# A change to a kernel

A Trainium2 kernel in raw Bass. Each change is traced through the code before it is run; then its result is given, and at the end why.

## The inputs

From the reference program:

~~~python
kernel_name = 'mk_gps_d1_gnn_r32_48c606'
~~~

The reference program's inputs, by name, type and shape:

~~~text
x: float32 [3125, 256]
src: int32 [50000]
dst: int32 [50000]
L0_gnn_W: float32 [256, 256]
L0_gnn_b: float32 [256]
L0_gnn_a_src: float32 [1, 8, 32]
L0_gnn_a_trg: float32 [1, 8, 32]
L0_mix_w_qkv: float32 [768, 256, 5]
L0_mix_bn_gamma: float32 [768]
L0_mix_bn_beta: float32 [768]
L0_mix_w_dw: float32 [768, 1, 5]
L0_mix_w_pw: float32 [768, 32, 1]
L0_mix_w_res: float32 [256, 512, 1]
L0_mix_b_res: float32 [256]
L0_ffn_Wr: float32 [256, 8]
L0_ffn_br: float32 [8]
L0_ffn_W1: float32 [8, 256, 256]
L0_ffn_b1: float32 [8, 256]
L0_ffn_g1: float32 [8, 256]
L0_ffn_be1: float32 [8, 256]
L0_ffn_m1: float32 [8, 256]
L0_ffn_v1: float32 [8, 256]
L0_ffn_W2: float32 [8, 256, 256]
L0_ffn_b2: float32 [8, 256]
L0_ffn_g2: float32 [8, 256]
L0_ffn_be2: float32 [8, 256]
L0_ffn_m2: float32 [8, 256]
L0_ffn_v2: float32 [8, 256]
L0_ffn_Wo: float32 [8, 256, 256]
L0_ffn_bo: float32 [8, 256]
~~~

## The kernel

This version passes the check below. Parts that the changes do not touch are left out, as marked.

~~~python
import math
from contextlib import ExitStack
import numpy as np
import concourse.bass as bass
from concourse import mybir
F32 = mybir.dt.float32
F32R = mybir.dt.float32r
I32 = mybir.dt.int32
ALU = mybir.AluOpType
ACT = mybir.ActivationFunctionType
AX = mybir.AxisListType
P = 128
N = 3125
E = 50000
F = 256
KC = F // P
H = 8
DH = F // H
NT = -(-N // P)
LASTN = N - (NT - 1) * P
NPAD = NT * P
# ... lines 22 to 27 left out
HW = F + 2 * H
# ... lines 29 to 37 left out
EC = 8
EG = EC * P
NG = -(-E // EG)
LASTE = E - (NG - 1) * EG
# ... lines 42 to 44 left out
SLOTS = 4
GPT = 2
UNITS = 2
PASSES = (NT - 1) // UNITS
# ... lines 49 to 51 left out
assert GPT * (NT - 1) == NG - 1 and PASSES * UNITS == NT - 1 and SLOTS == GPT * UNITS
CREDIT = 2
MM_CREDIT = 3
SPLIT = 2
def plus(a, b):
    if isinstance(b, int) and b == 0:
        return a
    if isinstance(a, int) and a == 0:
        return b
    return a + b
def cut(start, size):
    return slice(start, start + size) if isinstance(start, int) else bass.ds(start, size)
class Chain:
# ... lines 65 to 73 left out
    def turn(self, i, per, start=0):
        self.base, self.n, self.per = plus(i * per, self.first - start * per), 0, per
# ... lines 76 to 83 left out
def program(nc, a, out):
    with ExitStack() as ctx:
        def sb(name, shape, dt=F32):
            return ctx.enter_context(nc.sbuf_tensor(name, shape, dt))
        def sem(name):
            return ctx.enter_context(nc.semaphore(name))
        table = nc.dram_tensor("projected_rows", [NPAD, HW], F32, kind="Internal").ap()
        ranges = nc.dram_tensor("group_ranges", [2 * NG], I32, kind="Internal").ap()
        firsts = nc.dram_tensor("group_firsts", [2 * NG], I32, kind="Internal").ap()
        bank = [ctx.enter_context(nc.psum_tensor(f"bank{i}", [P, 512], F32)) for i in range(8)]
        b_q, b_k, b_v, b_o, b_r, b_hte = bank[:6]
        b_seg = bank[6:8]
        with ExitStack() as late:
            def late_sb(name, columns_, dt=F32R):
                return late.enter_context(nc.sbuf_tensor(name, [P, columns_], dt))
            late_sb("under_mixed", 2 * NPAD, F32)
            frh_all = late_sb("frh", KC * NPAD)
            frl_all = late_sb("frl", KC * NPAD)
            ew_all = late_sb("ew", (NT + 1) * ACOLS)
            g_late = [late_sb(f"g_late{i}", EC * HW) for i in range(SLOTS)]
        FRH, FRL = (b[:, :].rearrange("p (k n) -> p k n", k=KC) for b in (frh_all, frl_all))
        ew = ew_all[:, 0:4 * 3 * KC * F].rearrange("p (i h m k f) -> p i h m k f", i=2, h=2, m=3, k=KC)
        Z = sb("Z", [P, MC, NPAD])
        zflat = Z[:, :, :].rearrange("p c n -> p (c n)")
        x_in = zflat[:, 4 * NPAD:4 * NPAD + NT * F].rearrange("p (t f) -> p t f", f=F)
        mixed = Z[:, 0:2, :].rearrange("p c (t n) -> p t c n", n=P)
        frows = sb("frows", [P, (NT + 1) * ACOLS])
        FR = frows[:, 0:KC * NPAD].rearrange("p (k n) -> p k n", k=KC)
        ACC = frows[:, :].rearrange("p (t f) -> p t f", f=ACOLS)
        G = [sb(f"G{i}", [P, EC, HW]) for i in range(SLOTS)]
        hst = sb("hst", [P, NT + 1, 2 * H])
        tt_all = sb("TT", [P, 2 * MC * P])
        TT = [tt_all[:, i * MC * P:(i + 1) * MC * P].rearrange("p (c n) -> p c n", c=MC) for i in range(2)]
        wqkv = tt_all[:, :].rearrange("p (k n) -> p k n", k=KC)
        ip = sb("ip", [P, MC + 1, P])
        ident = ip[:, 0, :]
        wres = sb("wres", [P, OC // P, F])
        acol = sb("acol", [P, 4])
        bcol = sb("bcol", [P, KC])
        mixvec = sb("mixvec", [P, 3, MC])
        bres = sb("bres", [P, F])
        ones = sb("ones", [P, P])
# ... lines 126 to 145 stand in the diff
        above = sb("above", [P, NG])
        target = sb("target", [P, NG])
        dcur = sb("dcur", [P, 2])
        xkey = sb("xkey", [P, EC])
        xtmp = sb("xtmp", [P, EC])
        dstb_all = sb("dstb", [P, 2 * EG], I32)
        dstb = [dstb_all[:, i * EG:(i + 1) * EG] for i in range(2)]
        hsel = [sb(f"hsel{i}", [P, H]) for i in range(2)]
        negt = [sb(f"negt{i}", [P, 1]) for i in range(2)]
        htmp = sb("htmp", [P, H])
        ohT = [sb(f"ohT{i}", [P, EG]) for i in range(2)]
        oh = [sb(f"oh{i}", [P, EC, P]) for i in range(2)]
# ... lines 158 to 164 stand in the diff
        exs = sb("exs", [P, NT, H])
        mx2 = sb("mx2", [P, 4])
        mxr = sb("mxr", [2, 1])
        negc = sb("negc", [P, 1])
        guard = sb("guard", [P, 1])
        stats = sb("stats", [P, NT, 6])
        mv = sb("mv", [P, NT, 2])
        bmv = sb("bmv", [P, MC, 2])
        baff = sb("baff", [P, 2, MC])
        nodes = sb("nodes", [P, 16, NT])
        U = [sb(f"U{i}", [P, 3, 512]) for i in range(2)]
        bstats = U[0][:, 0, 0:MC * (NB + 1) * 6].rearrange("p (c b s) -> p c b s", c=MC, s=6)
        oT = sb("oT", [P, 512])
        junk = sb("junk", [P, 512])
        fvec = U[0][:, 0, 0:10 * KC * NX].rearrange("p (v e) -> p v e", v=10)
        ftmp = U[0][:, 0, 160:160 + 2 * KC * NX].rearrange("p (v e) -> p v e", v=2)
        faff = U[0][:, 0, 192:192 + 4 * KC * NX].rearrange("p (v e) -> p v e", v=4)
        gate = U[0][:, 1, 0:NT * NX].rearrange("p (t e) -> p t e", e=NX)
        spill = [junk[:, :].bitcast(mybir.dt.bfloat16)[:, i * 512:(i + 1) * 512] for i in range(2)]
        wT = junk[:, :].rearrange("p (c n) -> p c n", c=KC)
        bcolb = oT[:, 0:256].rearrange("p (c m) -> p c m", c=KC)
        wpw = oT[:, 256:256 + MC * 32].rearrange("p (c o) -> p c o", c=MC)
        ablk = sb("ablk", [P, KC, 2 * H])
        sq3 = [sb(f"sq3{i}", [P, 3]) for i in range(2)]
        tiny = sb("tiny", [P, 12])
        epsr = [sb(f"epsr{i}", [P, 2]) for i in range(2)]
        lneps = sb("lneps", [P, 1])
        ksum = sb("ksum", [P, 16])
        aff = [sb(f"aff{i}", [P, 4, KC]) for i in range(2)]
        wr = sb("wr", [P, KC, NX])
        brb = sb("brb", [P, NX])
        gred = sb("gred", [P, NT])
        gflat = [G[i][:, :, :].rearrange("p c n -> p (c n)") for i in range(SLOTS)]
        xr = [gflat[i][:, 0:F] for i in range(SLOTS)]
        hr = [gflat[i][:, F:2 * F] for i in range(SLOTS)]
        yr = [gflat[i][:, 2 * F:3 * F] for i in range(SLOTS)]
        xs2 = [gflat[i][:, 3 * F:4 * F] for i in range(SLOTS)]
        fs2 = [gflat[i][:, 4 * F:5 * F].rearrange("p (k n) -> p k n", k=KC) for i in range(SLOTS)]
        HB = KC * BLK
        hid = [oh[i][:, :, :].rearrange("p c w -> p (c w)").rearrange("p (k n) -> p k n", k=KC) for i in range(2)]
        hidh, hidl = ([[g_late[2 * m + i][:, j * HB:(j + 1) * HB].rearrange("p (k n) -> p k n", k=KC) for i in range(2)]
                       for m in range(2)] for j in range(2))
        raw = [b[:, 0:3 * KC * F].rearrange("p (m k f) -> p m k f", m=3, k=KC) for b in (tt_all, dstb_all.bitcast(F32))]
        bo4 = ohT[0][:, 0:TPB * F]
        gT = junk[:, 0:2 * P]
        names = ("rstd f0 inv_f0 n2 n t0 t1 t2 fsq no2 rs nf2 ff scale").split()
        nd = {k: nodes[:, i, :] for i, k in enumerate(names)}
        s = {}
        for names_ in (
            "x_pad x_in weights edge_fill edges",
            "idn consts",
            "vchain achain gchain diff",
# ... lines 217 to 230 stand in the diff
            "self_done weighed with_mix asm_done x2_ready",
            "xs2_ready tr2_done fs2_ready frh_ready frl_ready",
            "lg_mm lg_done sm_in sm_out gates gt_tr gt_ready",
            "bo_clear bo_in bo_mm x2b",
            "ffn_v faff_in faff_out w_hi w_lo",
            "h1_mm h1_r h1_hi h1_lo h2_mm h2_r h2_hi h2_lo",
            "y_mm y_add out_done",
        ):
            s.update({k: sem(k) for k in names_.split()})
        x_part = [sem(f"x_part{i}") for i in range((NT - 1) // XT)]
        gath = [sem(f"gath{i}") for i in range(SLOTS)]
        tout = [sem(f"tout{i}") for i in range(2)]
        h_back = [sem(f"h_back{i}") for i in range(SLOTS)]
        x_back = [sem(f"x_back{i}") for i in range(SLOTS)]
        w_raw = [sem(f"w_raw{i}") for i in range(2)]
        dstl = [sem(f"dstl{i}") for i in range(2)]
        def outputs_of(step):
            for j in range(-(-columns(step) // P)):
                size = min(P, columns(step) - j * P)
                yield j, slice(j * P, j * P + size), bank[4 + 2 * (step % 2) + j // 2][0:size, (j % 2) * F:(j % 2 + 1) * F]
        block = ctx.enter_context(nc.Block())
        @block.sync
        def _(sp):
            nc.sync.sem_inc(tout[0], 16)
            nc.sync.sem_inc(tout[1], 16)
            sp.wait_ge(s["x_pad"], 1)
            full = (NT - 1) * P
# ... lines 258 to 260 left out
            for dst, src in (
                (wx[:, :, 0:F], a["W"].rearrange("(k p) n -> p k n", p=P)),
# ... lines 263 to 272 left out
            whole = (NG - 1) * EG
            sp.dma_start(dst_rows[0:NG - 1, :], a["dst"][0:whole].rearrange("(g e) -> g e", e=EG)).then_inc(s["edges"], 16)
            sp.dma_start(dst_rows[NG - 1:NG, 0:LASTE], a["dst"][whole:E][None, :]).then_inc(s["edges"], 16)
            sp.dma_start(dst_rows[NG - 1:NG, LASTE:EG], a["dst"][whole:whole + EG - LASTE][None, :]).then_inc(s["edges"], 16)
            rest, part = divmod(LASTE, P)
            for buf, lay, flat in ((src_l, "src_l", "src"), (dst_l, "dst_l", "dst")):
# ... lines 279 to 287 left out
            sp.dma_start(first_i, firsts[None, 0:NG].broadcast_to([P, NG])).then_inc(s["rng_in"], 16)
            sp.dma_start(firstm_i, firsts[None, NG:2 * NG].broadcast_to([P, NG])).then_inc(s["rng_in"], 16)
            def table_rows(t, slot):
                sp.wait_ge(s["hp_ready"], plus(t, 1 + CREDIT))
                sp.dma_start(table[cut(t * P, P), :], hp[slot][:, :]).then_inc(tout[slot], 16)
            with sp.Fori(0, NT // 2) as i:
# ... lines 294 to 296 left out
            def targets(g, slot, edges):
                sp.wait_ge(s["dstb_free"], plus(g, 1))
                sp.dma_start(dstb[slot][:, 0:edges], a["dst"][cut(g * EG, edges)][None, :].broadcast_to([P, edges])).then_inc(dstl[slot], 16)
            with sp.Fori(0, (NG - 1) // 2) as i:
                for j in range(2):
                    targets(i * 2 + j, j, EG)
            targets(NG - 1, 0, LASTE)
            sp.wait_ge(s["no2_ready"], CREDIT + NT)
            sp.wait_ge(s["o_tr"], CREDIT + NT)
# ... lines 306 to 314 left out
            sp.wait_ge(s["g_free"], SLOTS + NG)
            for again in (rows_again, x_again):
                with sp.Fori(0, NT // SLOTS) as i:
# ... lines 318 to 329 left out
                for j in range(TPB):
                    row = (q * TPB + j) * NX
                    sp.dma_start(bo4[row:row + NX, j * F:(j + 1) * F], a["bo"]).then_inc(s["bo_in"], 16)
            with sp.Fori(0, NX // 2 - 1) as i:
                for j in range(2):
                    sp.wait_ge(s["w_hi"], plus(i * 2, j + 1))
                    sp.wait_ge(s["w_lo"], plus(i * 2, j + 1))
                    weights(plus(i * 2, j + 2), j)
            full = (NX - 1) * STEPS
            for b in range(STEPS):
                sp.wait_ge(s["y_add"], full + b + 1 + CREDIT)
                for t in range(first_tile_of(b), first_tile_of(b) + STEP_TILES[b]):
                    rows = min(P, N - t * P)
                    sp.dma_start(out[t * P:t * P + rows, :].rearrange("n (c f) -> n c f", c=KC), mixed[0:rows, t]).then_inc(s["out_done"], 16)
            sp.wait_ge(s["out_done"], 16 * NT)
        @block.gpsimd
        def _(pool):
            g = nc.gpsimd
            chain = Chain(pool, s["gchain"])
            g.memset(x_in[:, NT - 1, :], 0.0).then_inc(s["x_pad"], 1)
            g.memset(src_l[:, NG - 1, :], 0).then_inc(s["edge_fill"], 1)
            g.memset(dst_l[:, NG - 1, :], PAD_DST).then_inc(s["edge_fill"], 1)
            g.memset(ones[:, :], 1.0).then_inc(s["consts"], 1)
            g.memset(ablk[:, :, :], 0.0).then_inc(s["consts"], 1)
            g.memset(ip[:, 1:MC + 1, :], 0.0).then_inc(s["consts"], 1)
            chain.link(g.memset(ident[:, :], 0.0))
            g.iota(row_i, pattern=[[1, P]], base=0, channel_multiplier=0).then_inc(s["consts"], 1)
# ... lines 357 to 399 stand in the diff
            def self_loop(t, slot, uses):
                pool.wait_ge(h_back[slot], uses)
                e = exs[:, cut(t, 1), :].rearrange("p a h -> p (a h)")
                g.tensor_tensor(yr[slot].rearrange("p (h d) -> p h d", h=H), hr[slot].rearrange("p (h d) -> p h d", h=H),
                                e[:, :, None].broadcast_to([P, H, DH]), ALU.mult).then_inc(s["gchain"], 1)
                pool.wait_ge(s["gchain"], plus(t, 2))
                acc = ACC[:, cut(t, 1), 0:F].rearrange("p a f -> p (a f)")
                g.tensor_tensor(acc, acc, yr[slot], ALU.add).then_inc(s["self_done"], 1)
            with pool.Fori(0, NT // SLOTS) as i:
                for j in range(SLOTS):
                    self_loop(plus(i * SLOTS, j), j, plus(i * 16, 16))
            self_loop(NT - 1, 0, NT // SLOTS * 16 + 16)
            g.memset(bo4, 0.0).then_inc(s["bo_clear"], 1)
        @block.scalar
        def _(act):
            A = nc.scalar
            A.sem_inc(s["z_copied"], 3)
            A.sem_inc(s["oT_ready"], 1)
            A.sem_inc(s["mixed_ready"], 1)
            A.sem_inc(s["nf2_ready"], CREDIT)
            A.sem_inc(s["h1_hi"], 1)
            A.sem_inc(s["h2_hi"], 1)
            A.sem_inc(s["h1_r"], CREDIT)
            A.sem_inc(s["h2_r"], CREDIT)
            A.sem_inc(s["u_evac"], 3)
            A.sem_inc(s["no2_ready"], CREDIT)
            act.wait_ge(s["rsq_in"], 1)
            A.activation(nd["t0"], nd["t1"], ACT.Sqrt).then_inc(s["rsq_out"], 1)
            act.wait_ge(s["rsq_in"], 2)
            A.activation(nd["n"], nd["n2"], ACT.Sqrt).then_inc(s["rsq_out"], 1)
            act.wait_ge(s["ln_in"], 1)
            A.activation(nd["t1"], nd["t0"], ACT.Ln).then_inc(s["ln_out"], 1)
            act.wait_ge(s["wa_mm"], 1)
            A.copy(wx[:, :, F:HW], b_r[:, 0:KC * 2 * H].rearrange("p (k h) -> p k h", k=KC)).then_inc(s["wx_ready"], 1)
# ... lines 434 to 442 stand in the diff
            features(NT - 1, 0)
            act.wait_ge(s["exs_in"], 1)
            A.activation(exs[:, :, :], exs[:, :, :], ACT.Exp, bias=negc[:, 0:1]).then_inc(s["exs_out"], 1)
            def z_copy(b, n):
                for c in range(MC):
                    act.wait_ge(s["z_mm"], plus(b * MC, c + 1))
                    A.copy(Z[:, c, cut(b * BLK, n)], bank[c % 3][:, 0:n]).then_inc(s["z_copied"], 1)
            with act.Fori(0, NB) as b:
                z_copy(b, BLK)
            z_copy(NB, P)
            act.wait_ge(s["rsq_in"], 3)
            A.activation(baff[:, 0, :], baff[:, 1, :], ACT.Sqrt).then_inc(s["rsq_out"], 1)
            act.wait_ge(s["baff_ready"], 1)
            def batch_norm(t, slot, free):
                if free is not None:
                    act.wait_ge(s["u_mm"], free)
                for c in range(MC):
                    ins = A.activation(TT[slot][:, c, :], Z[:, c, cut(t * P, P)], ACT.Relu,
                                       bias=baff[:, 1, c:c + 1], scale=baff[:, 0, c:c + 1])
                ins.then_inc(s["tt_ready"], 1)
            def squares(t, slot):
                act.wait_ge(s["o_tr"], plus(t, 1))
                act.wait_ge(s["no2_ready"], plus(t, 1))
                for m in range(3):
                    act.wait_ge(s["u_mm"], plus(t * 3, m + 2))
                    act.wait_ge(s["u_evac"], plus(t * 3, m + 2))
                    A.activation(U[slot][:, m, :], bank[m][:, :], ACT.Copy if m == 2 else ACT.Relu)
                    A.activation(spill[(slot * 3 + m) % 2], bank[m][:, :], ACT.Square, accum_out=sq3[slot][:, m:m + 1]).then_inc(s["u_evac"], 1)
# ... lines 471 to 478 left out
            def out_features(t, slot):
                act.wait_ge(s["o_ready"], plus(t, 1))
                A.activation(U[slot][:, 1, :], U[slot][:, 0, :], ACT.Square, accum_out=nd["no2"][:, cut(t, 1)]).then_inc(s["no2_ready"], 1)
                act.wait_ge(s["o_tr"], plus(t, 1 + CREDIT))
                act.wait_ge(s["r_mm"], plus(t, 1))
                A.copy(oT[:, :], b_o[:, :]).then_inc(s["oT_ready"], 1)
            def mixed_out(t):
                act.wait_ge(s["r_mm"], plus(t, 2))
                A.copy(mixed[:, cut(t, 1)].rearrange("p a c n -> p (a c) n"),
                       b_r[:, 0:F].rearrange("p (c n) -> p c n", c=KC)).then_inc(s["mixed_ready"], 1)
            def exponentials(g, slot, par):
                act.wait_ge(s["zl_ready"], plus(g, 1))
                A.activation(G[slot][:, :, F:F + H], zed[par][:, :, :], ACT.Exp, bias=negc[:, 0:1]).then_inc(s["exp_done"], 1)
            def targets(g, par, uses, edges):
                act.wait_ge(dstl[par], uses)
                act.wait_ge(s["win_ready"], plus(g, 1))
                A.activation(ohT[par][:, 0:edges], dstb[par][:, 0:edges], ACT.Abs, bias=negt[par][:, 0:1]).then_inc(s["diff"], 1)
                act.wait_ge(s["diff"], plus(g, 1))
                A.activation(ohT[par][:, 0:edges], ohT[par][:, 0:edges], ACT.Relu, scale=-1.0, bias=1.0).then_inc(s["ohT_ready"], 1)
            def unit(i, v, before=2, groups=GPT, last=False):
                t = plus(i * UNITS, v)
                g = t * GPT
                def next_targets(k):
                    final = isinstance(i, int) and i == PASSES - 1 and v == UNITS - 1
                    if final and k == 1:
                        return
                    targets(plus(g, k + 2), k, plus(i * 32, (GPT * v + k + 2) // 2 * 16 + 16), LASTE if final else EG)
# ... lines 506 to 513 left out
                if groups and not last:
                    next_targets(1)
                    exponentials(plus(g, 2), (GPT * v + 2) % SLOTS, 0)
                    batch_norm(plus(t, 1), 1 - v, plus(t * 3, 1) if not isinstance(t, int) or t else None)
# ... lines 518 to 522 left out
            targets(0, 0, 16, EG)
            targets(1, 1, 16, EG)
# ... lines 525 to 528 left out
            with act.Fori(1, PASSES - 1) as i:
                for v in range(UNITS):
                    unit(i, v)
            for v in range(UNITS):
                unit(PASSES - 1, v)
            unit(PASSES, 0, last=True)
            unit(PASSES, 1, groups=0)
# ... lines 536 to 543 left out
            with act.Fori(0, NT // TPB) as i:
# ... lines 545 to 555 left out
            def features2(t, slot):
# ... lines 557 to 559 left out
                src = bank[slot][:, 0:F].rearrange("p (k n) -> p k n", k=KC)
                A.copy(fs2[slot][:, :, :], src).then_inc(s["fs2_ready"], 1)
                A.copy(FRH[:, :, cut(t * P, P)], src).then_inc(s["frh_ready"], 1)
            with act.Fori(0, NT // SLOTS) as i:
# ... lines 564 to 569 left out
            A.copy(gT[:, 0:P], bank[4][:, 0:P])
            A.copy(gT[0:NT * NX - P, P:2 * P], bank[4][0:NT * NX - P, P:2 * P]).then_inc(s["gt_ready"], 1)
            def split_weights(e, slot, uses, free):
                act.wait_ge(w_raw[slot], uses)
                if free is not None:
                    act.wait_ge(s["y_mm"], free)
                A.copy(ew[:, slot, 0], raw[slot][:, :, :, :]).then_inc(s["w_hi"], 1)
            def hidden(n, s_, layer):
                cols, par = columns(s_), s_ % 2
                mm, done, hi, lo = (s[f"h{layer + 1}_{x}"] for x in ("mm", "r", "hi", "lo"))
                for m in range(KC):
# ... lines 581 to 585 left out
                    A.activation(hid[layer][:, m, 0:cols], bank[2 * layer + m][:, 0:cols], ACT.Relu, bias=norm[:, 2 * layer + 1, m:m + 1],
# ... lines 587 to 591 left out
                act.wait_ge(done, plus(n * KC, KC + CREDIT))
                A.copy(hidh[layer][par][:, :, 0:cols], hid[layer][:, :, 0:cols]).then_inc(hi, 1)
            def step(i, s_):
                if not (isinstance(i, int) and s_ >= 2 * STEPS - 1):
# ... lines 596 to 602 left out
            def steps(i, last):
                for s_ in range(1, 2 * STEPS + (not last)):
                    if s_ == SPLIT:
                        split_weights(plus(i * 2, 1), 1, plus(i * 48, 48), plus(i * (2 * STEPS), CREDIT))
                    if s_ == SPLIT + STEPS and not last:
                        split_weights(plus(i * 2, 2), 0, plus(i * 48, 96), plus(i * (2 * STEPS), STEPS + CREDIT))
                    step(i, s_)
            with act.Fori(0, NX // 2 - 1) as i:
# ... lines 611 to 613 left out
        def _(pe):
            T = nc.tensor
            T.sem_inc(s["tr_done"], CREDIT)
            T.sem_inc(s["seg_ready"], 1)
            T.sem_inc(s["r_mm"], 1)
            T.sem_inc(s["u_mm"], 1)
            T.sem_inc(s["proj_mm"], CREDIT)
            T.sem_inc(s["o_tr"], CREDIT)
            T.sem_inc(s["tr2_done"], SLOTS)
            T.sem_inc(s["lg_mm"], SLOTS)
            T.sem_inc(s["y_mm"], CREDIT)
            T.sem_inc(s["h1_mm"], MM_CREDIT)
            T.sem_inc(s["h2_mm"], MM_CREDIT)
            pe.wait_ge(s["wa_ready"], 2)
            for k in range(KC):
                for c in range(KC):
                    T.matmul(b_r[:, k * 2 * H:(k + 1) * 2 * H], wT[:, c, k * P:(k + 1) * P], ablk[:, c, :], start=(c == 0), stop=(c == KC - 1))
            for c in range(KC):
                ins = T.matmul(b_r[:, 64:64 + 2 * H], bcolb[:, c, :], ablk[:, c, :], start=(c == 0), stop=(c == KC - 1))
            ins.then_inc(s["wa_mm"], 1)
            pe.wait_ge(s["idn"], 1)
            def turn(t, slot):
                pe.wait_ge(s["xs_ready"], plus(t, 1))
                if not (isinstance(t, int) and t < 2):
                    pe.wait_ge(s["fs_ready"], plus(t, -1))
                for c in range(KC):
                    ins = T.transpose(bank[slot][:, c * P:(c + 1) * P], xs[slot][:, c * P:(c + 1) * P], ident[:, :])
                ins.then_inc(s["tr_done"], 1)
            def project(t, slot):
# ... lines 643 to 658 stand in the diff
            pe.wait_ge(s["cm_in"], 1)
# ... lines 660 to 666 stand in the diff
                    pe.wait_ge(s["z_copied"], plus(b * MC, c + 1))
                    for k in range(KC):
                        ins = T.matmul(bank[c % 3][:, 0:n], wqkv[:, k, c * P:(c + 1) * P], FR[:, k, cut(b * BLK, n)],
                                       start=(k == 0), stop=(k == KC - 1))
                    ins.then_inc(s["z_mm"], 1)
            with pe.Fori(0, NB) as b:
                channels(b, BLK)
            channels(NB, P)
            pe.wait_ge(s["z_copied"], 3 + (NB + 1) * MC)
            def u_rows(t, slot):
                pe.wait_ge(s["tt_ready"], plus(t, 1))
                for m in range(3):
                    pe.wait_ge(s["u_evac"], plus(t * 3, m + 1))
                    for h in range(2):
                        c = 2 * m + h
                        ins = T.matmul(bank[m][:, h * 256:(h + 1) * 256], TT[slot][:, c, :], ip[:, 0:c + 2:c + 1, :], start=True, stop=True)
                    ins.then_inc(s["u_mm"], 1)
            def out_features(t, slot):
                pe.wait_ge(s["o_ready"], plus(t, 1))
                pe.wait_ge(s["oT_ready"], plus(t, 1))
                for c in range(4):
                    ins = T.transpose(b_o[:, c * P:(c + 1) * P], U[slot][:, 0, c * P:(c + 1) * P], ident[:, :])
                ins.then_inc(s["o_tr"], 1)
            def mixed_out(t):
                pe.wait_ge(s["oT_ready"], plus(t, 2))
                pe.wait_ge(s["mixed_ready"], plus(t, 1))
                for c in range(4):
                    half, src = divmod(c, 2)
                    ins = T.matmul(b_r[:, 0:F], oT[:, c * P:(c + 1) * P], wres[:, 2 * src + half, :], start=(c == 0), stop=(c == 3))
# ... lines 696 to 700 left out
            def per_edge(par, first_col):
                for c in range(EC):
                    ins = T.matmul(b_hte[:, first_col + c * H:first_col + (c + 1) * H], ohT[par][:, c * P:(c + 1) * P], hsel[par][:, :],
                                   start=True, stop=True)
                return ins
            def targets(g, par):
                pe.wait_ge(s["ohT_ready"], plus(g, 1))
                if not (isinstance(g, int) and g == 0):
                    pe.wait_ge(s["zl_ready"], g)
                per_edge(par, 0).then_inc(s["hte_ready"], 1)
            def sums_of(slot, par):
                for c in range(EC):
                    ins = T.matmul(b_seg[par][:, 0:ACOLS], oh[par][:, c, :], G[slot][:, c, 0:ACOLS], start=(c == 0), stop=(c == EC - 1))
                return ins
            def more_targets(g, par):
                more = pe.value_load(tab[0:1, cut(g, 1), 1], min_val=0, max_val=NPAD // P)
                with pe.If(more > 0):
                    with pe.Fori(0, more) as w:
# ... lines 719 to 722 left out
            def more_sums(g, slot, par):
                more = pe.value_load(tab[0:1, cut(g, 1), 1], min_val=0, max_val=NPAD // P)
                with pe.If(more > 0):
                    with pe.Fori(0, more) as w:
# ... lines 727 to 730 left out
            def step(g, k, first=False, left=3):
# ... lines 732 to 739 left out
                pe.wait_ge(s["acc_done"], plus(g, 1))
                sums_of(k % SLOTS, par).then_inc(s["seg_ready"], 1)
            def unit(t, v, before=2, lefts=(3, 3)):
# ... lines 743 to 745 left out
                if lefts:
                    u_rows(t, v)
                    step(g, GPT * v, first=isinstance(t, int) and t == 0, left=lefts[0])
# ... lines 749 to 757 left out
            with pe.Fori(1, PASSES - 1) as i:
# ... lines 759 to 766 left out
            def turn2(t, slot):
                pe.wait_ge(s["xs2_ready"], plus(t, 1))
                if not (isinstance(t, int) and t < SLOTS):
                    pe.wait_ge(s["frh_ready"], plus(t, 1 - SLOTS))
                for c in range(KC):
                    ins = T.transpose(bank[slot][:, c * P:(c + 1) * P], xs2[slot][:, c * P:(c + 1) * P], ident[:, :])
                ins.then_inc(s["tr2_done"], 1)
            def scores(t, slot):
                pe.wait_ge(s["fs2_ready"], plus(t, 1))
                pe.wait_ge(s["lg_done"], plus(t, 1))
                for c in range(KC):
                    ins = T.matmul(bank[SLOTS + slot][:, 0:NX], fs2[slot][:, c, :], wr[:, c, :], start=(c == 0), stop=(c == KC - 1))
# ... lines 779 to 782 left out
            with pe.Fori(0, NT // SLOTS - 1) as i:
# ... lines 784 to 792 left out
            T.transpose(bank[4][:, 0:P], flat[:, 0:P], ident[:, :])
            T.transpose(bank[4][0:NT * NX - P, P:2 * P], flat[:, P:NT * NX], ident[:, :]).then_inc(s["gt_tr"], 1)
            pe.wait_ge(s["gt_ready"], 1)
            pe.wait_ge(s["bo_in"], 16 * (P // NX))
            for n, (t, tiles) in enumerate(PAIRS):
# ... lines 798 to 802 left out
                T.matmul(bank[4 + n % 4][:, 0:tiles * F], gT[row:row + rows, t * NX // P * P:(t * NX // P + 1) * P],
                         bo4[row:row + rows, c:c + tiles * F], start=True, stop=True).then_inc(s["bo_mm"], 1)
            def split_product(out_, lh, ll, rh, rl, k):
                T.matmul(out_, lh, rh, start=(k == 0), stop=False)
                T.matmul(out_, lh, rl, start=False, stop=False)
                return T.matmul(out_, ll, rh, start=False, stop=(k == KC - 1))
            def first(n, s_, e):
# ... lines 810 to 814 left out
                for m in range(KC):
                    pe.wait_ge(s["h1_r"], plus(n * KC, m + 1))
                    w = slice(m * P, (m + 1) * P)
                    for k in range(KC):
                        ins = split_product(bank[m][:, 0:cols], ew[:, par, 0, 0, k, w], ew[:, par, 1, 0, k, w],
                                            FRH[:, k, nodes_], FRL[:, k, nodes_], k)
                    ins.then_inc(s["h1_mm"], 1)
            def second(n, s_):
# ... lines 823 to 825 left out
                for m in range(KC):
                    pe.wait_ge(s["h2_r"], plus(n * KC, m + 1))
                    w = slice(m * P, (m + 1) * P)
                    for k in range(KC):
                        ins = split_product(bank[2 + m][:, 0:cols], ew[:, w_par, 0, 1, k, w], ew[:, w_par, 1, 1, k, w],
# ... lines 831 to 856 left out
            with pe.Fori(0, NX // 2 - 1) as i:
# ... lines 858 to 860 left out
        def _(dve):
# ... lines 862 to 864 left out
            V.sem_inc(s["g_free"], SLOTS)
            V.sem_inc(s["hp_ready"], CREDIT)
            V.sem_inc(s["y_add"], CREDIT)
            V.sem_inc(s["h1_lo"], 1)
            V.sem_inc(s["h2_lo"], 1)
            V.sem_inc(s["frl_ready"], SLOTS)
            V.sem_inc(s["dstb_free"], 2)
            V.sem_inc(s["acc_done"], CREDIT)
            V.sem_inc(s["asm_done"], SLOTS)
            V.sem_inc(s["lg_done"], SLOTS)
# ... lines 875 to 894 left out
            for n, part in enumerate(x_part):
                dve.wait_ge(part, 16)
                with dve.Fori(0, XT // 4) as i:
# ... lines 898 to 949 left out
            V.tensor_copy(row_f[:, :], row_i)
# ... lines 951 to 953 left out
            V.tensor_copy(dst_f[:, :, :], dst_l[:, :, :])
            V.tensor_scalar(mod_l, dst_l, P - 1, None, ALU.bitwise_and)
            link(V.tensor_reduce(rng_i[:, 4:5], dst_rows, AX.X, ALU.max))
            link(V.tensor_reduce(rng_i[:, 2:3], dst_rows, AX.X, ALU.min))
            V.tensor_copy(mod_f[:, :, :], mod_l)
# ... lines 959 to 966 left out
            def norm1(t, slot):
                dve.wait_ge(s["tr_done"], plus(t, 1))
                V.tensor_scalar(xs[slot], x_in[:, cut(t, 1), :].rearrange("p a f -> p (a f)"), mv[:, cut(t, 1), 0],
                                nd["scale"][:, cut(t, 1)], ALU.subtract, ALU.mult).then_inc(s["xs_ready"], 1)
            def project(t, slot, use):
                dve.wait_ge(s["proj_mm"], plus(t, 1 + CREDIT))
                dve.wait_ge(tout[slot], plus(use * 16, 16))
                V.scalar_tensor_tensor(out=hst[:, cut(t, 1), :].rearrange("p a f -> p (a f)"), in0=bank[2 + slot][:, F:HW],
                                       scalar=nd["inv_f0"][:, cut(t, 1)], in1=hbias[:, F:HW], op0=ALU.mult, op1=ALU.add)
                V.scalar_tensor_tensor(out=hp[slot][:, :], in0=bank[2 + slot][:, 0:HW],
                                       scalar=nd["inv_f0"][:, cut(t, 1)], in1=hbias[:, :], op0=ALU.mult, op1=ALU.add).then_inc(s["hp_ready"], 1)
# ... lines 978 to 980 left out
            with dve.Fori(0, NT // 2 - 1) as i:
                for j in range(2):
                    norm1(plus(i * 2, j + 2), j)
                    project(plus(i * 2, j), j, i)
            for t in range(NT - 3, NT):
                if t + 2 < NT:
                    norm1(t + 2, t % 2)
                project(t, t % 2, t // 2)
            dve.wait_ge(s["hp_ready"], CREDIT + NT)
# ... lines 990 to 999 left out
            V.tensor_copy(firstm[:, :], firstm_i)
            link(V.tensor_copy(first_f[:, :], first_i))
# ... lines 1002 to 1006 left out
            link(V.tensor_tensor(dst_f[:, :, :], dst_f[:, :, :], first_f[:, :, None].broadcast_to([P, NG, EC]), ALU.subtract))
# ... lines 1008 to 1010 left out
            V.scalar_tensor_tensor(out=exs[:, :, :], in0=exs[:, :, :], scalar=SLOPE, in1=exs[:, :, :], op0=ALU.mult, op1=ALU.max).then_inc(s["exs_in"], 1)
# ... lines 1012 to 1017 left out
            with dve.Fori(0, NB) as b:
# ... lines 1019 to 1051 left out
            def later_windows(g):
                return dve.value_load(tab[0:1, cut(g, 1), 1], min_val=0, max_val=NPAD // P)
# ... lines 1054 to 1057 left out
            def h_trg_of_window(g, par, tile, order):
                order(V.tensor_scalar(htmp[:, :], hst[:, bass.ds(tile + 1, 1), H:2 * H].rearrange("p a h -> p (a h)"), column(below, g), None, ALU.mult))
                return V.scalar_tensor_tensor(out=hsel[par][:, :], in0=hst[:, bass.ds(tile, 1), H:2 * H].rearrange("p a h -> p (a h)"),
                                              scalar=column(above, g), in1=htmp[:, :], op0=ALU.mult, op1=ALU.add)
            def window(g, par):
                tile = first_tile(g)
                if not (isinstance(g, int) and g == 0):
                    dve.wait_ge(s["win_ready"], g)
                V.tensor_scalar(htmp[:, :], hst[:, bass.ds(tile + 1, 1), H:2 * H].rearrange("p a h -> p (a h)"), column(below, g), None,
# ... lines 1067 to 1069 left out
                V.scalar_tensor_tensor(out=hsel[par][:, :], in0=hst[:, bass.ds(tile, 1), H:2 * H].rearrange("p a h -> p (a h)"),
                                       scalar=column(above, g), in1=htmp[:, :], op0=ALU.mult, op1=ALU.add).then_inc(s["win_ready"], 1)
            def scores(g, slot, par, uses, here=None):
                z = zed[par][:, :, :]
                dve.wait_ge(gath[slot], uses)
                dve.wait_ge(s["hte_ready"], plus(g, 1))
                V.tensor_tensor(z, G[slot][:, :, F:F + H], b_hte[:, 0:EC * H].rearrange("p (c h) -> p c h", c=EC), ALU.add).then_inc(s["z_done"], 1)
                if here is not None:
                    onehot(oh[1 - par][:, :, :], of_group(key, here))
                more = later_windows(g)
                with dve.If(more > 0):
                    V.memset(dcur[:, 0:1], 0.0)
                    with dve.Fori(1, more + 1) as w:
# ... lines 1083 to 1090 left out
                        V.tensor_scalar(ohT[par][:, :], dstb[par][:, :], dcur[:, 1:2], None, ALU.is_equal)
                        h_trg_of_window(g, par, tile, drained).then_inc(s["xoT"], 1)
                        dve.wait_ge(s["xhte"], done + 1)
                        V.tensor_tensor(z, z, b_hte[:, 256:256 + EC * H].rearrange("p (c h) -> p c h", c=EC), ALU.add)
# ... lines 1095 to 1098 left out
                V.sem_inc(s["dstb_free"], 1)
            def onehot(out_, keys):
                return V.tensor_tensor(out_, keys[:, :, None].broadcast_to([P, EC, P]), row_f[:, None, :].broadcast_to([P, EC, P]), ALU.is_equal)
            def of_group(buf, g):
                return buf[:, cut(g, 1), :].rearrange("p a c -> p (a c)")
            def messages(g, slot, par, parts):
                dve.wait_ge(s["exp_done"], plus(g, 1))
                for rows, cs in parts:
                    V.tensor_tensor(mxe[0:rows, cs, :], mxe[0:rows, cs, :], G[slot][0:rows, cs, F:F + H], ALU.max)
                m3 = G[slot][:, :, 0:F].rearrange("p c (h d) -> p c h d", h=H)
                V.tensor_tensor(m3, m3, G[slot][:, :, F:F + H][:, :, :, None].broadcast_to([P, EC, H, DH]), ALU.mult).then_inc(s["msg_ready"], 1)
            def accumulate(g, par, tile):
                for part, mask in ((tile, above), (tile + 1, below)):
                    rows = ACC[:, bass.ds(part, 1), :].rearrange("p a f -> p (a f)")
                    ins = V.scalar_tensor_tensor(out=rows, in0=b_seg[par][:, 0:ACOLS], scalar=column(mask, g), in1=rows, op0=ALU.mult, op1=ALU.add)
                return ins
            def collect(g, slot, par):
                tile, more = first_tile(g), later_windows(g)
                dve.wait_ge(s["acc_done"], plus(g, CREDIT))
                dve.wait_ge(s["seg_ready"], plus(g, 2))
                accumulate(g, par, tile).then_inc(s["acc_done"], 1)
                with dve.If(more > 0):
                    V.memset(dcur[:, 0:1], 0.0)
                    with dve.Fori(1, more + 1) as w:
# ... lines 1123 to 1136 left out
                V.sem_inc(s["g_free"], 1)
            rest, part = divmod(LASTE, P)
            def step(g, i, k, first=False, left=3):
# ... lines 1140 to 1142 left out
                if left >= 1:
                    scores(plus(g, 1), (k + 1) % SLOTS, 1 - par, plus(i * (16 * EC), (k + 1) // SLOTS * (16 * EC) + 16 * EC), here=g)
                else:
                    onehot(oh[par][:, :, :], of_group(key, g))
                messages(g, k % SLOTS, par, [(P, slice(0, EC))] if left else [(P, slice(0, rest)), (part, slice(rest, rest + 1))])
                if not first:
                    collect(plus(g, -1), (k - 1) % SLOTS, 1 - par)
            def unit(i, v, before=2, lefts=(3, 3)):
                t = plus(i * UNITS, v)
                g = plus(i * SLOTS, GPT * v)
                first = isinstance(t, int) and t == 0
# ... lines 1154 to 1161 left out
            scores(0, 0, 0, 16 * EC)
# ... lines 1163 to 1167 left out
            with dve.Fori(1, PASSES - 1) as i:
                ch.turn(i, 4 * UNITS, 1)
                for v in range(UNITS):
                    unit(i, v)
            ch.leave(PASSES - 2)
            for v in range(UNITS):
                unit(PASSES - 1, v, lefts=(3, 3) if v + 1 < UNITS else (2, 1))
            unit(PASSES, 0, lefts=(0,))
# ... lines 1176 to 1186 left out
            dve.wait_ge(s["no2_ready"], CREDIT + NT)
# ... lines 1188 to 1198 left out
            with dve.Fori(0, NT // TPB) as i:
# ... lines 1200 to 1202 left out
            dve.wait_ge(s["nf2_ready"], CREDIT + NT)
# ... lines 1204 to 1236 left out
            def residual(t, slot, uses):
                dve.wait_ge(s["with_mix"], plus(t, 1))
                dve.wait_ge(x_back[slot], uses)
# ... lines 1240 to 1244 left out
            def assemble(i, j):
                t = plus(i * SLOTS, j)
                known = isinstance(t, int)
# ... lines 1248 to 1257 left out
            with dve.Fori(1, NT // SLOTS) as i:
# ... lines 1259 to 1274 left out
            def gate_rows(t, slot):
                dve.wait_ge(s["lg_mm"], plus(t, 1 + SLOTS))
                V.tensor_tensor(gate[:, cut(t, 1), :].rearrange("p a e -> p (a e)"), bank[SLOTS + slot][:, 0:NX], brb[:, :], ALU.add).then_inc(s["lg_done"], 1)
            for t in range(AHEAD):
                norm2(t, t)
            with dve.Fori(0, NT // SLOTS - 1) as i:
# ... lines 1281 to 1297 left out
            for n, (t, tiles) in enumerate(PAIRS):
                dve.wait_ge(s["bo_mm"], n + 1)
                m = mixed[:, t:t + tiles]
                V.tensor_tensor(m, m, bank[4 + n % 4][:, 0:tiles * F].rearrange("p (t c n) -> p t c n", t=tiles, c=KC), ALU.add).then_inc(s["x2b"], 1)
# ... lines 1302 to 1310 left out
            def add_outputs(n, s_, e):
                dve.wait_ge(s["y_mm"], plus(n, 1 + CREDIT))
                dve.wait_ge(s["y_add"], plus(n, CREDIT))
# ... lines 1314 to 1337 left out
            with dve.Fori(0, NX // 2 - 1) as i:
                steps(i, False)
            steps(NX // 2 - 1, True)
def _layout(i):
# ... lines 1342 to 1347 left out
    def per_partition(v):
        return chunked(v).reshape(MC, P).T
    whole = (NG - 1) * EG
    tail = {k + "_t": g(k)[whole:whole + LASTE // P * P].reshape(LASTE // P, P).T for k in ("src", "dst")}
    arrays = {
        **tail,
        "x": g("x"), "src": g("src"), "dst": g("dst"),
        "src_l": g("src")[:whole].reshape(NG - 1, EC, P).transpose(2, 0, 1),
        "dst_l": g("dst")[:whole].reshape(NG - 1, EC, P).transpose(2, 0, 1),
        "W": g("L0_gnn_W"), "WT": g("L0_gnn_W").T, "b": g("L0_gnn_b"), "bcol": g("L0_gnn_b").reshape(KC, P).T,
        "acol": np.concatenate([g("L0_gnn_a_src").reshape(KC, P).T, g("L0_gnn_a_trg").reshape(KC, P).T], axis=1),
        "wqkv": chunked(g("L0_mix_w_qkv")[:, :, 2]).reshape(C2, F).T,
        "wpw": g("L0_mix_w_pw")[:, :, 0].reshape(2, 4, 3, 32, 32).transpose(1, 4, 2, 0, 3).reshape(P, MC, 32),
        "mixvec": np.stack([per_partition(g("L0_mix_bn_gamma")), per_partition(g("L0_mix_bn_beta")),
                            per_partition(g("L0_mix_w_dw")[:, 0, 2])], axis=1),
        "wres": g("L0_mix_w_res")[:, :, 0].T, "b_res": g("L0_mix_b_res"),
        "fvec": np.stack([cols(g("L0_ffn_" + n)) for n in ("b1", "g1", "be1", "m1", "v1", "b2", "g2", "be2", "m2", "v2")], axis=1),
# ... lines 1365 to 1378 left out
~~~

## The check

Each version is built for the chip and then run in the instruction-level simulator with its race detector on. The run must end, and the outputs must be finite and agree with the reference within bounds. A version can fail by a data race, a semaphore race, a deadlock, NaN or inf, wrong values, a read of memory that it has not written, or a refusal by the build. The simulator fills memory that was never written with NaN and refuses most reads of bytes that still belong to an earlier tile.

## Change 1, to the kernel above

~~~diff
--- before.py
+++ after.py
@@ -126,20 +126,19 @@
         row_f = sb("row_f", [P, P])
         col_i = sb("col_i", [P, 1], I32)
         col_f = sb("col_f", [P, 1])
-        early = [G[i][:, :, :].bitcast(I32).rearrange("p c n -> p (c n)") for i in range(SLOTS)]
-        dst_rows = early[3][0:NG, 0:EG]
-        dst_l = early[2][:, 0:NG * EC].rearrange("p (g c) -> p g c", c=EC)
-        mod_l = early[2][:, NG * EC:2 * NG * EC].rearrange("p (g c) -> p g c", c=EC)
+        early = zflat[:, 0:NPAD].bitcast(I32)
+        dst_rows = early[0:NG, 0:EG]
+        dst_l = early[:, EG:EG + NG * EC].rearrange("p (g c) -> p g c", c=EC)
+        mod_l = early[:, EG + NG * EC:EG + 2 * NG * EC].rearrange("p (g c) -> p g c", c=EC)
         src_l = sb("src_l", [P, NG, EC], I32)
-        idx = [sb(f"idx{i}", [P, EC], I32) for i in range(SLOTS)]
         dst_f = sb("dst_f", [P, NG, EC])
         mod_f = sb("mod_f", [P, NG, EC])
         key = sb("key", [P, NG, EC])
         rng_i = sb("rng_i", [NG, 6], I32)
         tab = sb("tab", [1, NG, 2], I32)
-        first_i = early[1][:, 0:NG]
-        firstm_i = early[1][:, NG:2 * NG]
-        row_i = early[1][:, 128:256]
+        first_i = early[:, 2048:2048 + NG]
+        firstm_i = early[:, 2048 + NG:2048 + 2 * NG]
+        row_i = early[:, 2176:2176 + P]
         first_f = sb("first_f", [P, NG])
         firstm = sb("firstm", [P, NG])
         below = sb("below", [P, NG])
@@ -158,7 +157,6 @@
         hp = [oh[i][:, :, :].rearrange("p c w -> p (c w)")[:, F:F + HW] for i in range(2)]
         wx = ohT[0][:, 0:KC * HW].rearrange("p (k n) -> p k n", k=KC)
         hbias = ohT[0][:, KC * HW:(KC + 1) * HW]
-        fs = [ohT[1][:, i * F:(i + 1) * F].rearrange("p (k n) -> p k n", k=KC) for i in range(2)]
         xs = [ohT[1][:, (2 + i) * F:(3 + i) * F] for i in range(2)]
         zed = [sb(f"zed{i}", [P, EC, H]) for i in range(2)]
         mxe = sb("mxe", [P, EC, H])
@@ -217,14 +215,14 @@
             "rsq_in rsq_out ln_in ln_out",
             "wa_ready wa_mm wx_ready",
             "rng_ready rng_out rng_in",
-            "xs_ready tr_done fs_ready fr_copied proj_mm hp_ready",
+            "xs_ready tr_done fs_ready proj_mm hp_ready",
             "cm_in cm_tr cm_red cm_mm exs_in exs_out",
             "z_mm z_copied z_stats baff_ready",
             "tt_ready u_mm u_evac fsq_ready qk_ready eps_ready",
             "o_ready o_tr oT_ready r_mm mixed_ready no2_ready",
             "dstb_free hsel_tmp win_ready ohT_ready hte_ready",
             "z_done zl_ready exp_done msg_ready",
-            "seg_ready acc_done g_free idx_ready",
+            "seg_ready acc_done g_free",
             "xoT xhte xoh xseg",
             "mx_in mx_all",
             "ft_ready nf2_ready th_in th_out",
@@ -357,43 +355,19 @@
             g.iota(col_i[:, :], pattern=[[0, 1]], base=0, channel_multiplier=1).then_inc(s["consts"], 1)
             g.affine_select(out=ident[:, :], in_=ident[:, :], compare_op=ALU.not_equal, fill=1.0, base=0,
                             pattern=[[-1, P]], channel_multiplier=1).then_inc(s["idn"], 1)
-            def keep(t, slot):
-                pool.wait_ge(s["fs_ready"], plus(t, 1))
-                g.tensor_copy(FR[:, :, cut(t * P, P)], fs[slot][:, :, :]).then_inc(s["fr_copied"], 1)
-            g.sem_inc(s["fr_copied"], CREDIT)
-            with pool.Fori(0, NT // 2) as i:
-                for j in range(2):
-                    keep(plus(i * 2, j), j)
-            keep(NT - 1, 0)
-            def sources(grp, slot, uses):
-                if not isinstance(uses, int) or uses:
-                    pool.wait_ge(gath[slot], uses)
-                g.tensor_copy(idx[slot][:, :], src_l[:, cut(grp, 1), :].rearrange("p a c -> p (a c)")).then_inc(s["idx_ready"], 1)
-            def gather(grp, slot, nxt):
-                pool.wait_ge(s["idx_ready"], plus(grp, 1))
-                pool.wait_ge(s["g_free"], plus(grp, 1))
-                if nxt is not None:
-                    sources(*nxt)
+            def gather(grp):
+                slot = grp % SLOTS
+                pool.wait_ge(s["g_free"], grp + 1)
                 for c in range(EC):
                     g.indirect_dma_start(
                         out=G[slot][:, c, :], out_offset=None, in_=table[:, :],
-                        in_offset=bass.IndirectOffsetOnAxis(ap=idx[slot][:, c:c + 1], axis=0),
+                        in_offset=bass.IndirectOffsetOnAxis(ap=src_l[:, grp, c:c + 1], axis=0),
                     ).then_inc(gath[slot], 16)
             pool.wait_ge(s["edges"], 16 * 9)
             pool.wait_ge(tout[0], 16 * (1 + NT - NT // 2))
             pool.wait_ge(tout[1], 16 * (1 + NT // 2))
-            pool.wait_ge(s["exs_in"], 1)
-            sources(0, 0, 0)
-            def with_next(grp, place, i, j):
-                gather(grp, place % SLOTS, (plus(grp, 1), (place + 1) % SLOTS, plus(i * (16 * EC), (j + 1) // SLOTS * (16 * EC))))
-            for g_ in range(SLOTS):
-                with_next(g_, g_, 0, g_)
-            with pool.Fori(1, PASSES - 1) as i:
-                for j in range(SLOTS):
-                    with_next(plus(i * SLOTS, j), j, i, j)
-            for g_ in range((PASSES - 1) * SLOTS, NG - 1):
-                with_next(g_, g_, g_ // SLOTS, g_ % SLOTS)
-            gather(NG - 1, (NG - 1) % SLOTS, None)
+            for grp in range(NG):
+                gather(grp)
             g.sem_inc(s["self_done"], SLOTS)
             pool.wait_ge(s["mx_in"], 1)
             g.partition_all_reduce(mx2[:, 1:2], mx2[:, 0:1], P, bass.bass_isa.ReduceOp.max).then_inc(s["mx_all"], 1)
@@ -434,9 +408,7 @@
             A.copy(hbias[:, F:HW], b_r[:, 64:64 + 2 * H]).then_inc(s["wx_ready"], 1)
             def features(t, slot):
                 act.wait_ge(s["tr_done"], plus(t, 1 + CREDIT))
-                act.wait_ge(s["proj_mm"], plus(t, 1))
-                act.wait_ge(s["fr_copied"], plus(t, 1))
-                A.copy(fs[slot][:, :, :], bank[slot][:, 0:F].rearrange("p (k n) -> p k n", k=KC)).then_inc(s["fs_ready"], 1)
+                A.copy(FR[:, :, cut(t * P, P)], bank[slot][:, 0:F].rearrange("p (k n) -> p k n", k=KC)).then_inc(s["fs_ready"], 1)
             with act.Fori(0, NT // 2) as i:
                 for j in range(2):
                     features(plus(i * 2, j), j)
@@ -643,16 +615,12 @@
                 pe.wait_ge(s["fs_ready"], plus(t, 1))
                 pe.wait_ge(s["hp_ready"], plus(t, 1))
                 for c in range(KC):
-                    ins = T.matmul(bank[2 + slot][:, 0:HW], fs[slot][:, c, :], wx[:, c, :], start=(c == 0), stop=(c == KC - 1))
+                    ins = T.matmul(bank[2 + slot][:, 0:HW], FR[:, c, cut(t * P, P)], wx[:, c, :], start=(c == 0), stop=(c == KC - 1))
                 ins.then_inc(s["proj_mm"], 1)
             pe.wait_ge(s["wx_ready"], 2)
             turn(0, 0)
             turn(1, 1)
-            with pe.Fori(0, NT // 2 - 1) as i:
-                for j in range(2):
-                    project(plus(i * 2, j), j)
-                    turn(plus(i * 2, j + 2), j)
-            for t in range(NT - 3, NT):
+            for t in range(NT):
                 project(t, t % 2)
                 if t + 2 < NT:
                     turn(t + 2, t % 2)
@@ -660,7 +628,6 @@
             T.transpose(b_hte[0:2, 0:P], mx2[:, 0:2], ident[:, :]).then_inc(s["cm_tr"], 1)
             pe.wait_ge(s["cm_red"], 1)
             T.matmul(b_hte[:, 256:257], ones[0:2, :], mxr[:, :], start=True, stop=True).then_inc(s["cm_mm"], 1)
-            pe.wait_ge(s["fr_copied"], NT + CREDIT)
             pe.wait_ge(s["hp_ready"], CREDIT + NT)
             def channels(b, n):
                 for c in range(MC):
~~~

### Trace

1. The hunks in order.
   - Buffers: `early` leaves `G[1..3]` and becomes `zflat[:, 0:NPAD].bitcast(I32)`. `dst_rows`, `dst_l`, `mod_l`, `first_i`, `firstm_i` and `row_i` move with it, and the `idx` tiles go.
   - `fs` in `ohT[1]` goes.
   - Semaphores `fr_copied` and `idx_ready` go.
   - Pool: `keep`, `sources` and the wait on `exs_in` go. `gather` is unrolled over 49 groups, with offsets read from `src_l`.
   - ACT: `features` writes `FR` directly and loses its waits on `proj_mm` and `fr_copied`.
   - PE: `project` takes its stationary operand from `FR` and is unrolled. The `fr_copied` wait before `channels` goes.

2. Layout of `early`. N=3125 gives NT=25 and NPAD=3200; E=50000 and EG=1024 give NG=49. In columns, `dst_rows` takes 0..1023 on 49 partitions. `dst_l` takes 1024..1415 (49*8=392), `mod_l` 1416..1807, `first_i` 2048..2096, `firstm_i` 2097..2145 and `row_i` 2176..2303. Nothing overlaps and all of it ends below 3200. `x_in` starts at `4 * NPAD` = 12800, so the x loads and the x pad memset stay clear. The bitcast is 4 bytes to 4 bytes, so it changes no extents.

3. Which other names cover Z chunk 0? `mixed` is `Z[:, 0:2, :]`, and `under_mixed` lies beneath it. `mixed` is written by ACT's `mixed_out` after the Z phase. The first writer of chunk 0 is `z_copy`: `A.copy(Z[:, c, cut(b * BLK, n)], ...)`. Could it run before DVE has read `first_i`, `firstm_i` or `dst_l`? ACT runs `act.wait_ge(s["exs_in"], 1)` before the Exp and therefore before `z_copy`. DVE raises `exs_in` on the `scalar_tensor_tensor` over `exs`, which stands after `V.tensor_copy(firstm[:, :], firstm_i)`, after the linked copy of `first_i`, and after the earlier reads of `dst_l`, `mod_l`, `dst_rows` and `row_i`. The Trainium skill gives VectorE a strict FIFO queue and says the next op does not start until the pipe empties. The `firstm_i` read is followed by the linked `first_f` copy, itself the read closest to the signal, and further ops, so both are finished by then. This semaphore also guarded the old placement; it now guards ACT's write where it used to guard Pool's gather.

4. What of DMA writes into `early`? `edges` and `rng_in` transfers must land before DVE can consume them, and DVE's consumption precedes `exs_in`. DVE's waits on those two are in lines left out. The DMA sources and counts are untouched, and the destinations are the same names. Pool's memset of `dst_l` still raises `edge_fill`, and the iota of `row_i` still raises `consts`.

5. Removed Pool wait on `exs_in`. The gathers may now write `G` before DVE finishes its setup. Does `G` still have an early reader? `xr`, `hr`, `yr`, `xs2` and `fs2` live in `gflat`, but they belong to the phase after `g_free` reaches `SLOTS + NG`. The `g_late` tiles are later too. With `early` gone, no printed early name lies in `G`, so the gathers have nothing to overwrite. Does Pool need `exs_in` for `self_loop`, which reads `exs`? By then it has waited for `g_free` values that DVE raises after its `exs` work, and for `mx_in`. ACT's Exp of `exs` precedes its own `exp_done` signals, which `messages` waits for before `collect`. The order survives.

6. Gather counts. `g_free` begins at 4. Groups 0..3 wait for 1..4 and go at once. Group 4 (slot 0) waits for 5, met when DVE has collected group 0. Group 48 (slot 0) waits for 49, meaning 45 collections, so group 44, the previous user of slot 0, is done. `collect` follows `seg_ready`, so PE has read the slot. `gath[0]` gets 128 per group. DVE waits for 128 before scores of group 0, and slot 0 is reissued only after that wait and its collection. Increments of two uses therefore cannot mix. The removed `gath` wait in `sources` protected `idx`, which no longer exists.

7. Offsets. `src_l[:, grp, c:c + 1]` is [128, 1] int32, the shape of the old `idx[slot][:, c:c + 1]`. Writers: the Pool memset of group 48 and the `edges` DMAs. There are three transfers for `dst_rows` and two layouts that share the left-out loop body; `16 * 9` is unchanged and agrees with three per layout. Pool waits for it before the first gather. Nothing printed rewrites `src_l` afterwards. The padding value 0 is a valid row.

8. Table rows. `tout[0]` needs 16*14=224: 16 initial plus 13 even tiles. `tout[1]` needs 16*13=208: 16 plus 12. All 25 table writes have landed before a gather reads.

9. `features` and `FR`. ACT's `features(t)` waits for `tr_done` >= t+3, with 2 preset, and reads `bank[t%2]`. Its output tile t is distinct each time, so dropping `proj_mm` opens no reuse hazard: that wait protected the two `fs` slots. PE's `turn(2)` waits for `fs_ready` >= 1, so bank 0 has been read. A middle tile, turn(14), waits for 13, which covers features(12). The last, turn(24), waits for 23, which covers features(22). `project(t)` waits for `fs_ready` >= t+1, so its columns of `FR` are written. At t=24 that is 25.

10. `bank[2 + slot]` reuse: `project(2)` waits for `hp_ready` >= 3, with 2 preset, so DVE has read tile 0. `project(24)` waits for 25, which is tile 22. Unrolling gives 25 projects and turns 2..24, the same total as the old 22+3. Operands are fp32 SBUF with a 128-column stationary and a 272-column output (1088 bytes), inside one bank.

11. `channels` without `fr_copied`. It reads all of `FR` on PE. PE itself passed `fs_ready` >= 25 in `project(24)`, and ACT is now the only writer of `FR`. Does `ACC`, which shares `frows`, start too soon? Its first write is in lines left out, but it must follow `channels`' reads just as before, and the new `FR` writes end before `z_mm` begins.

12. Other traces of removed names: no printed line reads `fs`, `idx`, `fr_copied` or `idx_ready`. `proj_mm` keeps its DVE waiter and its preset. `ohT[1]` columns 0..511 only lose a user. SBUF use falls.

13. The riskiest new access is ACT's `z_copy` over the index scratch in Z chunk 0, closed by `act.wait_ge(s["exs_in"], 1)`. Next is PE reading `FR`, closed by `fs_ready`. No printed line leaves a fault, and the remaining doubt is an early user of `Z` or `G` in an omitted line. The forecast is a pass.

Verdict before the run: it passes the check (chance of passing: 88 in 100).

### Result

The version passed the check. It also gave the right result on a Trainium2 chip.

## Why change 1 passed

A near version was refused by the build:

~~~text
AssertionError: a register-held lhsT / LDWEIGHTS address is not supported with float32 operands
  line 1347, in kernel: program(nc, args, out)
  line 585, in program: @block.tensor
  line 625, in _: project(plus(i * 2, j), j)
  line 618, in project: ins = T.matmul(bank[2 + slot][:, 0:HW], FR[:, c, cut(t * P, P)], wx[:, c, :], start=(c == 0), stop=(c == KC - 1))
~~~

From that version to this one:

~~~diff
--- before.py
+++ after.py
@@ -621,9 +621,5 @@
             turn(0, 0)
             turn(1, 1)
-            with pe.Fori(0, NT // 2 - 1) as i:
-                for j in range(2):
-                    project(plus(i * 2, j), j)
-                    turn(plus(i * 2, j + 2), j)
-            for t in range(NT - 3, NT):
+            for t in range(NT):
                 project(t, t % 2)
                 if t + 2 < NT:
~~~

The place that could most easily have broken is PE's `project`. Its stationary operand changed from `fs[slot][:, c, :]` to `FR[:, c, cut(t * P, P)]`, which is fp32. In the old loop `slot` was the Python integer `j`, so the `fs` address was fixed even under `pe.Fori`. The new slice depends on `t`. Under `pe.Fori` that is a register expression, and `cut` returns `bass.ds(start, size)`.

The near version kept that loop. The build refused it at `project(plus(i * 2, j), j)`: "a register-held lhsT / LDWEIGHTS address is not supported with float32 operands". The rule comes from the message.

Only the loop differs here. `for t in range(NT):` makes `t` an integer from 0 to 24, so `cut` gives a plain slice and each of the 25 projects has a fixed stationary address. `channels` still reads `FR[:, k, cut(b * BLK, n)]` under `pe.Fori`, but as the moving operand, which the message does not name.

The data order holds too: `pe.wait_ge(s["fs_ready"], plus(t, 1))` puts ACT's write of an `FR` tile before PE's read, and `act.wait_ge(s["exs_in"], 1)` stands before `z_copy` overwrites the index scratch.

The trace in hindsight. No step found the deciding fact. Step 10 came nearest: it recounted the unrolled loop (22+3 = 25 projects) and called the operands legal by dtype and size, without asking whether the `lhsT` address sits in a register. Its counts are right.

Step 3 is false in "the next op does not start until the pipe empties": the skill adds that a next op that is not held starts earlier. The reads there also have linked ops behind them.

Steps 3, 4, 7 and 11 lean on left-out lines: DVE's setup order and its waits, the edge loop behind `16 * 9`, and the first `ACC` write. The pass settles those doubts for the simulator, and the chip run gave the right result.

To carry over. When a change makes an fp32 stationary matmul operand depend on the tile index, check that the index is a Python integer at each call, because the build refuses a register-held `lhsT` address with float32 operands; a fixed slot buffer inside a runtime loop may have been avoiding this.
